# A change to a kernel

A Trainium2 kernel in raw Bass. Each change is traced through the code before it is run; then its result is given, and at the end why.

## The inputs

From the reference program:

~~~python
kernel_name = 'mk_conv_seq_d2_conv_nchw256_r2_6fe9de'
~~~

The reference program's inputs, by name, type and shape:

~~~text
x: float32 [8, 128, 32, 32]
L0_conv_norm_w: float32 [128]
L0_conv_norm_b: float32 [128]
L0_conv_wq: float32 [128, 128]
L0_conv_bq: float32 [128]
L0_conv_wk: float32 [128, 128]
L0_conv_bk: float32 [128]
L0_conv_wv: float32 [128, 128]
L0_conv_bv: float32 [128]
L0_conv_wp: float32 [128, 128]
L0_conv_bp: float32 [128]
L1_conv_w1: float32 [49, 32]
L1_conv_b1: float32 [32]
L1_conv_w2: float32 [32, 3]
L1_conv_b2: float32 [3]
L1_conv_wr: float32 [128, 128]
~~~

## The kernel

This version passes the check below. Parts that the changes do not touch are left out, as marked.

~~~python
from contextlib import ExitStack
import numpy as np
import concourse.bass as bass
from concourse import mybir
F32 = mybir.dt.float32
F32R = mybir.dt.float32r
ALU = mybir.AluOpType
ACT = mybir.ActivationFunctionType
AX = mybir.AxisListType
B, C, SIDE = 8, 128, 32
N = SIDE * SIDE
P = 128
HALF = 512
TILES = N // P
GROUPS = 16
GN_EPS = 1e-6
SCALE = float(C) ** -0.5
TAPS = 7
NK = TAPS * TAPS
KEPS = 1e-8
NZ = 7
CH = 16 * NZ
NF = (NK + 1) // 2
UA = 2 * CH + 2 * NF
UB = 4 * NZ
UR = UA + TILES * UB
UW = TILES * UA + UB
HID = 32
T_U1, T_U2, T_PR, T_EX, T_COS = 0, HALF, 2 * HALF, 2 * HALF + 2 * P, 2 * HALF + 2 * P + 2 * CH
T_END = T_COS + N
K_MID, K_LO, K_ROWS = 32, 64, 96
LO = 64
M_EYE, M_AVG, M_MASK, M_SEL = 0, P, 2 * P, 2 * P + 16
M_XY = M_SEL + K_ROWS
M_ONES = M_XY + 2
M_MEAN = M_ONES + NK
M_SELT = M_MEAN + 1
M_END = M_SELT + K_ROWS
ML_P2, ML_P = 0, 1
ML_ABS, ML_BIG = 3, 5
ML_TINY, ML_RB = 6, 7
ML_S, ML_A = 8, 10
ML_SQ, ML_N2, ML_NR = 12, 14, 15
ML_M, ML_D = 16, 17
ML_GE = 18
ML_SC, ML_SGN = 20, 22
ML_NN, ML_RN = 23, 24
ML_UV = 25
ML_LAM, ML_L2 = 27, 28
ML_E, ML_K, ML_RS = 29, 30, 31
ML_END = 32
GAM = 2 * NZ * CH
def shape_tables():
# ... lines 54 to 81 left out
    for hl in range(4):
        for w in range(SIDE):
            ana[hl * SIDE + w, TILES * UA + hl * NZ:TILES * UA + (hl + 1) * NZ] = z[w]
    syn = np.zeros((P, T_END))
    for w in range(16):
        for q in range(NZ):
            syn[w * NZ + q, T_U1 + w:T_U1 + HALF:16] = -z[:, q]
            syn[w * NZ + q, T_U2 + w * SIDE:T_U2 + (w + 1) * SIDE] = -z[:, q]
    for c in range(2):
        for hl in range(16):
            for a in range(NZ):
                for q in range(NZ):
                    v = z[16 * c + hl, a]
                    syn[hl * NZ + q, T_PR + c * P + a * NZ + q] = v
                    for half in (0, LO):
                        syn[half + a * NZ + q, T_EX + c * CH + hl * NZ + q] = -v
    for third in (0, K_MID, K_LO):
        syn[third:third + NF, T_COS:T_COS + N] = \
            np.stack([np.outer(d[a], d[b]).real.ravel() for a, b in centre])
    g1 = np.stack([np.einsum("rs,w->swr", o[a], d[b]).real.reshape(NZ, -1) for a, b in taps])
# ... lines 102 to 105 left out
    gam = np.zeros((K_ROWS, GAM + NK * NK))
    for third in (0, K_MID, K_LO):
        gam[third:third + NF] = g
    misc = np.zeros((P, M_END))
# ... lines 110 to 113 left out
    for i, (a, b) in enumerate(taps):
        for third in (0, K_MID, K_LO):
            misc[i, M_SEL + third + min(i, NK - 1 - i)] = 1
            t = b * TAPS + a
# ... lines 118 to 124 left out
def attention_filter_kernel(nc, x, norm_w, norm_b, wq, bq, wk, bk, wv, bv, wp, bp, w1, b1, w2, b2,
# ... lines 126 to 128 left out
    with ExitStack() as ctx:
        def sb(name, shape, dt=F32):
            return ctx.enter_context(nc.sbuf_tensor(name, shape, dt))
        def sem(name):
            return ctx.enter_context(nc.semaphore(name))
        X = sb("X", [P, B * N])
        T = sb("T", [P, N])
        HNH, HNL = sb("HNH", [P, N], F32R), sb("HNL", [P, N], F32R)
        QH, QL = sb("QH", [P, N], F32R), sb("QL", [P, N], F32R)
        KH, KL = sb("KH", [P, N], F32R), sb("KL", [P, N], F32R)
        VH, VL = sb("VH", [P, TILES, P], F32R), sb("VL", [P, TILES, P], F32R)
        E = sb("E", [P, 4 * N])
        ETH = sb("ETH", [P, 2 * TILES * HALF], F32R)
        ETL = sb("ETL", [P, 2 * TILES * HALF], F32R)
        XTH, XTL = sb("XTH", [P, TILES, P], F32R), sb("XTL", [P, TILES, P], F32R)
        R = sb("R", [P, B * UR])
        ANH, ANL = sb("ANH", [P, UW], F32R), sb("ANL", [P, UW], F32R)
        SYN = sb("SYN", [P, T_END])
        MISC = sb("MISC", [P, M_END])
        WRAW = E[:, 0:5 * P].rearrange("p (i c) -> p i c", i=5)
        WT = E[:, 5 * P:9 * P].rearrange("p (i c) -> p i c", i=4)
        WPT = E[:, 9 * P:10 * P]
        WH, WL = sb("WH", [P, 4, P], F32R), sb("WL", [P, 4, P], F32R)
        VEC = sb("VEC", [P, 6])
        BQS, BVP = sb("BQS", [P, 1]), sb("BVP", [P, 1])
        STAT = sb("STAT", [P, 12])
        MV = sb("MV", [P, 2])
        GM, GD, GS = sb("GM", [P, 1]), sb("GD", [P, 1]), sb("GS", [P, 1])
        GA, GB = sb("GA", [P, 1]), sb("GB", [P, 1])
        MINUS_HALF, ONE = sb("MINUS_HALF", [P, 1]), sb("ONE", [P, 1])
        UNUSED = sb("UNUSED", [P, 1])
        NMX, RS, RI = sb("NMX", [P, 2]), sb("RS", [P, 4]), sb("RI", [P, 4])
# ... lines 161 to 163 left out
        ML = sb("ML", [NK, ML_END, B])
        FR = R[:, :].rearrange("p (b u) -> p b u", b=B)[:, :, 2 * CH:2 * CH + 2 * NF]
        K = sb("K", [NK, B])
        K3 = sb("K3", [K_ROWS, 2 * B], F32R)
        PS = ctx.enter_context(nc.psum_tensor("PS", [P, 8 * HALF], F32))
        eye = MISC[:, M_EYE:M_EYE + P]
        avg = MISC[:, M_AVG:M_AVG + P]
        QI, KI, VI, RI_ = 0, 1, 2, 3
        def s_bank(t):
            return PS[:, (t % 2) * N:(t % 2 + 1) * N]
        def bank(i, n=HALF, parts=P):
            return PS[0:parts, i * HALF:i * HALF + n]
        ET_BANK, PV_BANK, MISC_BANK = 4, 6, 7
        GN1_AT, GN2_AT, W1S_AT = 256, 288, 320
        LAST_PV_BANK, LAST_U_BANK = 0, 1
        MIX_BANK = (5, 7)
        at = [0]
        def carve(n):
            a = at[0]
            at[0] += n
            return ETH[:, a:a + n], ETL[:, a:a + n]
        SYH, SYL = carve(T_END)
        RTH, RTL = carve(4 * P)
        V3 = carve(P)[0]
        VTH, VTL = carve(4 * P)
        GH, GL = carve(4 * CH)
        ZH, ZL = carve(N)
        KB = carve(P)[0]
# ... lines 192 to 194 left out
        KHAT, KX, ZF, GF = E[:, 0:N], E[:, N:2 * N], E[:, 2 * N:3 * N], E[:, 3 * N:3 * N + 4 * CH]
        RST = T[:, 0:4 * P]
        R3S = T[0:NK, 4 * P:5 * P]
        G3S = T[0:NK, 7 * P:8 * P]
        GC = T[0:CH, 5 * P:5 * P + B * 4 * NZ]
        G3C = E[0:NK, 3 * N + 4 * CH:3 * N + 4 * CH + B * NK]
        names = """
            d_x0 d_xs d_w d_w2 d_vec d_misc d_ana d_syn d_mlp d_gam d_out
            g_one p_wt v_wpt v_wt p_bvp v_bvp v_bqs a_wh v_wl a_ah g_al v_w2r p_w1s v_w1s a_root
            v_st p_gn1 p_gn2 v_gn g_gn v_t a_hh v_hl g_hl
            p_q a_qh v_ql p_k a_kh v_kl p_v a_vh v_vl
            p_s v_mx a_exp v_ri g_scl p_tr a_hi v_lo
            p_pv v_x1 g_x1 p_xt a_xh v_xl p_u a_ur
            v_m2 a_mag p_c25 v_c25 p_hid v_hid p_par v_ml v_n2 a_nr a_lam v_ex a_ex p_sum v_k p_k3 a_k3 v_k3
            g_g3z a_gam g_gam p_g v_g a_sh v_syl
            g_rst p_rt a_rth v_rtl p_r3 a_r3 v_g3s p_v3 a_v3h v_v3l v_gf a_gh v_gl p_vt a_vth v_vtl
            a_kbh p_kh a_kh2 g_kx p_z v_z a_zh g_zl p_o v_o""".split()
        s = {n: sem(n) for n in names}
        block = ctx.enter_context(nc.Block())
        def passes(hi1, lo1, hi2, lo2):
            return ((hi1, hi2), (hi1, lo2), (lo1, hi2))
        def attention(run, eng):
            run(0, True, False, True)
            with eng.Fori(1, B - 1) as b:
                run(b, True, True, True)
            run(B - 1, True, True, False)
            run(B, False, True, False)
        def synthesis(first, step, eng):
            first()
            step(0, 3)
            with eng.Fori(1, B - 3) as i:
                step(i, 3)
            for i in range(B - 3, B):
                step(i, B - 1 - i)
        def is_later(n):
            return not isinstance(n, int) or n > 0
        @block.sync
        def _(sp):
            sp.dma_start(MISC[:], misc).then_inc(s["d_misc"], 16)
            for i, w in ((0, wq), (1, wk), (4, wr)):
                sp.dma_start(WRAW[:, i, :], w).then_inc(s["d_w"], 16)
            sp.wait_ge(s["d_vec"], 16 * 6)
            sp.dma_start(R[:, 0:UW], ana).then_inc(s["d_ana"], 16)
            sp.dma_start(W1[:], w1).then_inc(s["d_mlp"], 16)
            sp.dma_start(B1[:], b1.rearrange("(c a) -> c a", a=1)).then_inc(s["d_mlp"], 16)
            sp.dma_start(W2[:], w2).then_inc(s["d_mlp"], 16)
            sp.dma_start(B2[:], b2.rearrange("(a c) -> a c", a=1).broadcast_to([NK, 3]))\
                .then_inc(s["d_mlp"], 16)
            for b in range(1, B):
                sp.dma_start(X[:, b * N:(b + 1) * N], x_v[b]).then_inc(s["d_xs"], 16)
            sp.dma_start(SYN[:], syn).then_inc(s["d_syn"], 16)
            sp.wait_ge(s["p_tr"], 2 * TILES * B)
            sp.dma_start(E[0:K_ROWS, 0:GAM + NK * NK], gam).then_inc(s["d_gam"], 16)
            with sp.Fori(0, B) as b:
                sp.wait_ge(s["v_o"], 2 * b + 2)
                sp.dma_start(out_v[:, bass.ds(b, 1), :], X[:, bass.ds(b * N, N)])\
                    .then_inc(s["d_out"], 16)
            sp.wait_ge(s["d_out"], 16 * B)
        @block.tensor
        def _(pe):
            def mm(o, a, b_, start, stop):
                return pe.matmul(o, a, b_, start=start, stop=stop)
            pe.wait_ge(s["d_misc"], 16)
            def group_norm_mean(n, bk_):
                pe.wait_ge(s["v_st"], 3 * n + 3)
                mm(bank(bk_)[:, GN1_AT:GN1_AT + 1], avg, MV[:, 0:1], True, True).then_inc(s["p_gn1"], 1)
            def group_norm_variance(n, bk_):
                pe.wait_ge(s["v_gn"], 8 * n + 3)
                mm(bank(bk_)[:, GN2_AT:GN2_AT + 1], avg, GD[:], True, True).then_inc(s["p_gn2"], 1)
            group_norm_mean(0, PV_BANK)
            pe.wait_ge(s["d_w"], 16 * 3)
            pe.wait_ge(s["d_w2"], 16 * 2)
            for slot, i in enumerate((0, 1, 3, 4)):
                ins = pe.transpose(bank(MISC_BANK)[:, slot * P:(slot + 1) * P], WRAW[:, i, :], eye)
            ins.then_inc(s["p_wt"], 1)
            group_norm_variance(0, PV_BANK)
            pe.wait_ge(s["v_wpt"], 1)
            pe.wait_ge(s["v_gn"], 4)
            pe.wait_ge(s["d_vec"], 16 * 6)
            mm(bank(PV_BANK)[:, 0:P], WRAW[:, 2, :], WPT, True, True)
            mm(bank(PV_BANK)[:, P:P + 1], WPT, VEC[:, 4:5], True, True).then_inc(s["p_bvp"], 1)
            def project(w, done, base):
                for h in range(2):
                    o = PS[:, base + h * HALF:base + (h + 1) * HALF]
                    for n, (a, r) in enumerate(passes(WH[:, w, :], WL[:, w, :],
                                                      HNH[:, h * HALF:(h + 1) * HALF],
                                                      HNL[:, h * HALF:(h + 1) * HALF])):
                        ins = mm(o, a, r, n == 0, n == 2)
                    ins.then_inc(s[done], 1)
            def scores(b, t):
                q0 = slice(t * P, (t + 1) * P)
                for n, (a, r) in enumerate(passes(QH[:, q0], QL[:, q0], KH, KL)):
                    for h in range(2):
                        ins = mm(s_bank(t)[:, h * HALF:(h + 1) * HALF], a,
                                 r[:, h * HALF:(h + 1) * HALF], n == 0, n == 2)
                ins.then_inc(s["p_s"], 1)
            def transposes(b, t):
                pe.wait_ge(s["g_scl"], TILES * b + t + 1)
                for k in range(2):
                    if is_later(b) or t > 0:
                        pe.wait_ge(s["v_lo"], 2 * (TILES * b + t) + k - 1)
                    for j in range(4):
                        c0 = (t % 4) * N + (4 * k + j) * P
                        ins = pe.transpose(bank(ET_BANK + k)[:, j * P:(j + 1) * P],
                                           E[:, c0:c0 + P], eye)
                    ins.then_inc(s["p_tr"], 1)
            def values(b, h, c, pv=PV_BANK):
                if c == 0:
                    pe.wait_ge(s["v_lo"], 16 * b + 8 * h + 8)
                    if pv == PV_BANK and (is_later(b) or h > 0):
                        pe.wait_ge(s["v_x1"], 2 * b + h)
                if h == 0 and c == 0:
                    pe.wait_ge(s["v_vl"], 2 * b + 1)
                if h == 0 and c == 2:
                    pe.wait_ge(s["v_vl"], 2 * b + 2)
                for j in (2 * c, 2 * c + 1):
                    e0 = (h * TILES + j) * HALF
                    for n, (a, r) in enumerate(passes(VH[:, j, :], VL[:, j, :],
                                                      ETH[:, e0:e0 + HALF], ETL[:, e0:e0 + HALF])):
                        ins = mm(bank(pv), a, r, j == 0 and n == 0, j == TILES - 1 and n == 2)
                if c == 3:
                    ins.then_inc(s["p_pv"], 1)
            def x1_transposes(p, h):
                pe.wait_ge(s["v_x1"], 2 * p + h + 1)
                for j in range(4):
                    c0 = h * HALF + j * P
                    ins = pe.transpose(bank(MISC_BANK)[:, j * P:(j + 1) * P], T[:, c0:c0 + P], eye)
                ins.then_inc(s["p_xt"], 1)
            def project_v(b, h):
                for j in range(4):
                    t0 = (4 * h + j) * P
                    for n, (a, r) in enumerate(passes(HNH[:, t0:t0 + P], HNL[:, t0:t0 + P],
                                                      WH[:, VI, :], WL[:, VI, :])):
                        ins = mm(bank(MISC_BANK)[:, j * P:(j + 1) * P], a, r, n == 0, n == 2)
                ins.then_inc(s["p_v"], 1)
            def in_tile(t, o):
                rows = slice(TILES * UA, UW)
                for n, (a, r) in enumerate(passes(XTH[:, t, :], XTL[:, t, :],
                                                  ANH[:, rows], ANL[:, rows])):
                    ins = mm(o[:, UA + t * UB:UA + (t + 1) * UB], a, r, n == 0, n == 2)
                return ins
            def over_tiles(t, o):
                cols = slice(t * UA, (t + 1) * UA)
                for n, (a, r) in enumerate(passes(XTH[:, t, :], XTL[:, t, :],
                                                  ANH[:, cols], ANL[:, cols])):
                    mm(o[:, 0:UA], a, r, t == 0 and n == 0, t == TILES - 1 and n == 2)
            def analysis(p):
                pe.wait_ge(s["v_xl"], 2 * p + 2)
                pe.wait_ge(s["g_al"], 1)
                for t in range(TILES // 2):
                    in_tile(t, bank(MISC_BANK))
                for t in range(TILES):
                    over_tiles(t, bank(MISC_BANK))
                for t in range(TILES // 2, TILES):
                    ins = in_tile(t, bank(MISC_BANK))
                ins.then_inc(s["p_u"], 1)
            def rt(n):
                pe.wait_ge(s["g_rst"], 2 * n + 2)
                if is_later(n):
                    pe.wait_ge(s["v_rtl"], n)
                else:
                    pe.wait_ge(s["v_lo"], 2 * TILES * B)
                for i in range(4):
                    ins = pe.transpose(bank(4)[0:CH, i * P:(i + 1) * P],
                                       RST[:, i * CH:(i + 1) * CH], eye)
                ins.then_inc(s["p_rt"], 1)
            def r3(n, after_mix=True):
                pe.wait_ge(s["v_rtl"], n + 1)
                pe.wait_ge(s["v_syl"], 1)
                if after_mix:
                    pe.wait_ge(s["v_o"], 2 * n - 3)
                m = 0
                for c in range(2):
                    w = slice(T_PR + c * P, T_PR + (c + 1) * P)
                    d_ = slice((2 + c) * P, (3 + c) * P)
                    for a, r in passes(SYH[0:CH, w], SYL[0:CH, w], RTH[0:CH, d_], RTL[0:CH, d_]):
                        ins = mm(bank(5)[:, 0:P], a, r, m == 0, m == 5)
                        m += 1
                ins.then_inc(s["p_r3"], 1)
            def v3(n):
                pe.wait_ge(s["a_r3"], n + 1)
                pe.wait_ge(s["v_g3s"], n + 1)
                mm(bank(5)[:, P:2 * P], G3S, R3S, True, True).then_inc(s["p_v3"], 1)
            def vt(n):
                pe.wait_ge(s["v_gl"], n + 1)
                for i in range(4):
                    d_ = slice(i * P, (i + 1) * P)
                    g = slice(i * CH, (i + 1) * CH)
                    jobs = list(passes(GH[0:CH, g], GL[0:CH, g], RTH[0:CH, d_], RTL[0:CH, d_]))
                    if i >= 2:
                        if i == 2:
                            pe.wait_ge(s["v_v3l"], n + 1)
                        w = slice(T_EX + (i - 2) * CH, T_EX + (i - 1) * CH)
                        jobs += [(SYH[:, w], V3), (SYL[0:NK, w], V3[0:NK, :])]
                    for m, (a, r) in enumerate(jobs):
                        ins = mm(bank(6)[0:CH, d_], a, r, m == 0, m == len(jobs) - 1)
                ins.then_inc(s["p_vt"], 1)
            def khat(n, h):
                if h == 0:
                    pe.wait_ge(s["v_syl"], 2)
                    pe.wait_ge(s["a_kbh"], n + 1)
                if is_later(n):
                    pe.wait_ge(s["a_kh2"], 2 * n + h - 1)
                w = slice(T_COS + h * HALF, T_COS + (h + 1) * HALF)
                mm(bank(2 + h), KB[0:K_ROWS, :], SYH[0:K_ROWS, w], True, True)\
                    .then_inc(s["p_kh"], 1)
            def z(b, h):
                pe.wait_ge(s["v_vtl"], b + 1)
                jobs = []
                d_ = slice((2 + h) * P, (3 + h) * P)
                for a, r in passes(VTH[0:CH, d_], VTL[0:CH, d_], SYH[0:CH, T_U2:T_U2 + HALF],
                                   SYL[0:CH, T_U2:T_U2 + HALF]):
                    jobs.append((bank(h), a, r))
                w = slice(T_U1 + h * 256, T_U1 + (h + 1) * 256)
                grid = bank(h).rearrange("c (h w) -> c h w", w=SIDE)
                for i in range(2):
                    d_ = slice(i * P, (i + 1) * P)
                    for a, r in passes(VTH[0:CH, d_], VTL[0:CH, d_], SYH[0:CH, w], SYL[0:CH, w]):
                        jobs.append((grid[:, :, 16 * i:16 * (i + 1)], a,
                                     r.rearrange("c (h w) -> c h w", w=16)))
                for m, (o, a, r) in enumerate(jobs):
                    ins = mm(o, a, r, m == 0, m == len(jobs) - 1)
                ins.then_inc(s["p_z"], 1)
            def mix(b, h):
                pe.wait_ge(s["g_zl"], 2 * b + h + 1)
                if is_later(b):
                    pe.wait_ge(s["v_o"], 2 * b + h - 1)
                d_ = slice(h * HALF, (h + 1) * HALF)
                for m, (a, r) in enumerate(passes(WH[:, RI_, :], WL[:, RI_, :], ZH[:, d_], ZL[:, d_])):
                    ins = mm(bank(MIX_BANK[h]), a, r, m == 0, m == 2)
                ins.then_inc(s["p_o"], 1)
            def image(b, cur, prev, nxt):
                p = b - 1
                if prev:
                    transposes(p, 6)
                if cur:
                    if prev:
                        pe.wait_ge(s["v_hl"], 2)
                        pe.wait_ge(s["g_hl"], b)
                        pe.wait_ge(s["a_exp"], TILES * b - 1)
                    else:
                        pe.wait_ge(s["v_wl"], 1)
                        pe.wait_ge(s["v_hl"], 1)
                    project(QI, "p_q", 0)
                    if prev:
                        pe.wait_ge(s["a_exp"], TILES * b)
                    project(KI, "p_k", N)
                for t in range(TILES):
                    if cur:
                        if t == 0:
                            if prev:
                                values(p, 0, 2)
                            else:
                                project_v(0, 0)
                            pe.wait_ge(s["v_kl"], 2 * b + 2)
                        if t >= 2:
                            pe.wait_ge(s["a_exp"], TILES * b + t - 1)
                        scores(b, t)
                        if t >= 2:
                            transposes(b, t - 2)
                        if nxt and t == 4:
                            group_norm_variance(b + 1, MISC_BANK)
                    if prev:
                        if t == 0 and not cur:
                            values(p, 0, 2)
                        if t == 1:
                            transposes(p, 7)
                            values(p, 0, 3)
                        pv = PV_BANK if cur else LAST_PV_BANK
                        if t == 2:
                            values(p, 1, 0, pv=pv)
                            pe.wait_ge(s["a_ur"], b)
                            x1_transposes(p, 0)
                        if t == 3:
                            values(p, 1, 1, pv=pv)
                            if nxt:
                                pe.wait_ge(s["v_xl"], 2 * p + 1)
                                group_norm_mean(b + 1, MISC_BANK)
                        if t == 4:
                            values(p, 1, 2, pv=pv)
                        if t == 5:
                            if not cur:
                                rt(0)
                            values(p, 1, 3, pv=pv)
                    if cur:
                        if not prev and t == 1:
                            pe.wait_ge(s["v_vl"], 1)
                            project_v(0, 1)
                        if not prev and t == 3:
                            pe.wait_ge(s["v_vl"], 2)
                            group_norm_mean(1, MISC_BANK)
                        if prev and t == 4:
                            if nxt:
                                pe.wait_ge(s["v_gn"], 8 * b + 12)
                            else:
                                pe.wait_ge(s["v_xl"], 2 * p + 1)
                            project_v(b, 0)
                        if prev and t == 5:
                            pe.wait_ge(s["v_vl"], 2 * b + 1)
                            project_v(b, 1)
                    if t == 6 and not cur:
                        o = bank(LAST_U_BANK)
                        pe.wait_ge(s["v_xl"], 2 * p + 1)
                        for k in range(TILES // 2):
                            in_tile(k, o)
                        x1_transposes(p, 1)
                        for k in range(TILES):
                            if k == TILES // 2:
                                pe.wait_ge(s["v_xl"], 2 * p + 2)
                            over_tiles(k, o)
                        for k in range(TILES // 2, TILES):
                            ins = in_tile(k, o)
                        ins.then_inc(s["p_u"], 1)
                        r3(0, False)
                    if t == 6 and cur:
                        if prev:
                            pe.wait_ge(s["v_vl"], 2 * b + 2)
                            x1_transposes(p, 1)
                        else:
                            pe.wait_ge(s["d_mlp"], 16 * 4)
                            mm(bank(PV_BANK)[0:NF, W1S_AT:W1S_AT + HID],
                               MISC[0:NK, M_SEL:M_SEL + NF], W1[:], True, True)\
                                .then_inc(s["p_w1s"], 1)
                            pe.wait_ge(s["v_w1s"], 1)
                        values(b, 0, 0)
                    if t == 7 and cur:
                        if prev:
                            analysis(p)
                        values(b, 0, 1)
            attention(image, pe)
            A, D = bank(6), bank(7)
            pe.wait_ge(s["a_mag"], 1)
            for b in range(B):
                ins = mm(A[0:NF, b:b + 1], R[:, b * UR + 2 * CH + NF:b * UR + UA],
                         MISC[:, M_MEAN:M_MEAN + 1], True, True)
            ins.then_inc(s["p_c25"], 1)
            pe.wait_ge(s["v_c25"], 1)
            mm(D[0:HID, 0:B], W1S[:], C25[:], True, True).then_inc(s["p_hid"], 1)
            pe.wait_ge(s["v_hid"], 1)
            pe.wait_ge(s["v_w2r"], 1)
            for j in range(3):
                ins = mm(A[0:NK, 32 + j * B:32 + (j + 1) * B], W2R[:, j, :], HIDV[:], True, True)
            ins.then_inc(s["p_par"], 1)
            def kernel_and_borders():
                pe.wait_ge(s["a_ex"], 1)
                mm(A[0:NK, 64:64 + B], MISC[0:NK, M_ONES:M_ONES + NK], ML[:, ML_K, :], True, True)\
                    .then_inc(s["p_sum"], 1)
                pe.wait_ge(s["v_k"], 1)
                for g, w in enumerate((M_SEL, M_SELT)):
                    ins = mm(A[0:K_ROWS, 96 + g * B:96 + (g + 1) * B], MISC[0:NK, w:w + K_ROWS],
                             K[:], True, True)
                ins.then_inc(s["p_k3"], 1)
                pe.wait_ge(s["v_k3"], 1)
                pe.wait_ge(s["a_r3"], 1)
                pe.wait_ge(s["g_gam"], 1)
                for i in range(2 * NZ):
                    ins = mm(bank(5)[0:CH, i * 2 * B:(i + 1) * 2 * B],
                             GAMR[:, i * CH:(i + 1) * CH], K3[:], True, True)
                ins.then_inc(s["p_g"], 1)
                pe.wait_ge(s["g_gam"], 2)
                for i in range(NK):
                    ins = mm(bank(4)[0:NK, i * B:(i + 1) * B], GAM3R[:, i * NK:(i + 1) * NK],
                             K3[:, 0:B], True, True)
                ins.then_inc(s["p_g"], 1)
            def first():
                kernel_and_borders()
                khat(0, 0)
                khat(0, 1)
                pe.wait_ge(s["v_g"], 3)
                v3(0)
                vt(0)
                rt(1)
# ... lines 567 to 582 left out
        def _(act):
# ... lines 584 to 594 left out
            def hn_hi(b):
                act.wait_ge(s["v_t"], b + 1)
                act.activation(HNH[:], T[:], ACT.Copy).then_inc(s["a_hh"], 1)
# ... lines 598 to 601 left out
            def project_hi(dst, base, bias, done, out_sem, b):
                for h in range(2):
                    act.wait_ge(s[done], 2 * b + h + 1)
                    act.activation(dst[:, h * HALF:(h + 1) * HALF],
                                   PS[:, base + h * HALF:base + (h + 1) * HALF], ACT.Identity,
                                   bias=bias).then_inc(s[out_sem], 1)
            def exp(b, t):
                act.wait_ge(s["v_mx"], TILES * b + t + 1)
                act.activation(E[:, (t % 4) * N:(t % 4 + 1) * N], s_bank(t), ACT.Exp,
                               bias=NMX[:, t % 2:t % 2 + 1],
                               accum_out=RS[:, t % 4:t % 4 + 1]).then_inc(s["a_exp"], 1)
            def et_hi(b, t):
                h, i = t // 4, t % 4
                et = ETH[:, :].rearrange("p (h j n) -> p h j n", h=2, j=TILES)
                for k in range(2):
                    act.wait_ge(s["p_tr"], 2 * (TILES * b + t) + k + 1)
                    act.activation(et[:, h, 4 * k:4 * k + 4, i * P:(i + 1) * P],
                                   bank(ET_BANK + k).rearrange("p (j n) -> p j n", j=4),
                                   ACT.Copy).then_inc(s["a_hi"], 1)
            def misc_hi(dst, done, n, out_sem):
                act.wait_ge(s[done], n)
                act.activation(dst, bank(MISC_BANK).rearrange("p (j n) -> p j n", j=4), ACT.Copy)\
                    .then_inc(s[out_sem], 1)
            def k_hi(n):
                if is_later(n):
                    act.wait_ge(s["p_kh"], 2 * n)
                else:
                    act.wait_ge(s["v_k3"], 1)
                act.activation(KB[0:K_ROWS, :], K3[:, bass.ds(n, 1)].bitcast(F32)
                               .broadcast_to([K_ROWS, P]), ACT.Copy).then_inc(s["a_kbh"], 1)
            def g_hi(n):
                act.wait_ge(s["v_gf"], n + 1)
                if is_later(n):
                    act.wait_ge(s["p_vt"], n)
                act.activation(GH[0:CH, :], GF[0:CH, :], ACT.Copy).then_inc(s["a_gh"], 1)
            def khat_copy(n, h):
                act.wait_ge(s["p_kh"], 2 * n + h + 1)
                if is_later(n):
                    act.wait_ge(s["g_kx"], 2 * n + h - 1)
                act.activation(KHAT[:, h * HALF:(h + 1) * HALF], bank(2 + h), ACT.Copy)\
                    .then_inc(s["a_kh2"], 1)
            def copy(dst, src, done, n, out_sem):
                act.wait_ge(s[done], n)
                act.activation(dst, src, ACT.Copy).then_inc(s[out_sem], 1)
            def z_hi(b, h):
                d_ = slice(h * HALF, (h + 1) * HALF)
                copy(ZH[:, d_], ZF[:, d_], "v_z", 2 * b + h + 1, "a_zh")
            def rt_hi(n):
                copy(RTH[0:CH, :], bank(4, HALF, CH), "p_rt", n + 1, "a_rth")
            def r3_copy(n):
                copy(R3S, bank(5, P, NK), "p_r3", n + 1, "a_r3")
            def v3_hi(n):
                copy(V3, bank(5)[:, P:2 * P], "p_v3", n + 1, "a_v3h")
            def vt_hi(n):
                copy(VTH[0:CH, :], bank(6, HALF, CH), "p_vt", n + 1, "a_vth")
            def image(b, cur, prev, nxt):
# ... lines 658 to 661 left out
                if cur:
                    if not prev:
                        act.wait_ge(s["v_bqs"], 1)
                    project_hi(QH, 0, BQS[:, 0:1], "p_q", "a_qh", b)
                    project_hi(KH, N, VEC[:, 3:4], "p_k", "a_kh", b)
                for t in range(TILES):
                    if prev and t == 0:
# ... lines 669 to 679 left out
                    if prev:
                        if t == 2 and not cur:
                            act.wait_ge(s["d_syn"], 16)
                            act.wait_ge(s["p_pv"], 2 * p + 1)
                            act.activation(SYH, SYN[:], ACT.Copy).then_inc(s["a_sh"], 1)
                        if t == 5 and not cur:
                            rt_hi(0)
# ... lines 687 to 710 left out
            def roots():
                act.wait_ge(s["v_n2"], 1)
                act.activation(ML[:, ML_NR, :], ML[:, ML_N2, :], ACT.Sqrt).then_inc(s["a_nr"], 1)
                act.activation(ML[:, ML_LAM, :], ML[:, ML_P2, :], ACT.Exp).then_inc(s["a_lam"], 1)
                act.activation(GAM3R, GAM3S, ACT.Copy).then_inc(s["a_gam"], 1)
# ... lines 716 to 750 left out
        def _(dve):
            TT, TS, STT = dve.tensor_tensor, dve.tensor_scalar, dve.scalar_tensor_tensor
            def stats(n):
                for h in range(2):
                    dve.bn_stats(STAT[:, 6 * h:6 * h + 6], X[:, bass.ds(n * N + h * HALF, HALF)])\
                        .then_inc(s["v_st"], 1)
                dve.wait_ge(s["v_st"], 3 * n + 2)
            def stats_end():
                dve.bn_aggr(MV[:], STAT[:]).then_inc(s["v_st"], 1)
            def group_norm_a(n, bk_):
                dve.wait_ge(s["p_gn1"], n + 1)
                TT(GM[:], bank(bk_)[:, GN1_AT:GN1_AT + 1], MV[:, 0:1], ALU.subtract).then_inc(s["v_gn"], 1)
                dve.wait_ge(s["v_gn"], 8 * n + 1)
                TT(GS[:], GM[:], GM[:], ALU.mult).then_inc(s["v_gn"], 1)
                dve.wait_ge(s["v_gn"], 8 * n + 2)
                TT(GD[:], GS[:], MV[:, 1:2], ALU.add).then_inc(s["v_gn"], 1)
            def group_norm_b(n, bk_):
                dve.wait_ge(s["p_gn2"], n + 1)
                TS(GS[:], bank(bk_)[:, GN2_AT:GN2_AT + 1], GN_EPS, None, ALU.add).then_inc(s["v_gn"], 1)
            def group_norm_c(n):
                dve.wait_ge(s["g_gn"], n + 1)
                TS(GA[:], GD[:], VEC[:, 0:1], None, ALU.mult).then_inc(s["v_gn"], 1)
                TT(GS[:], GM[:], MV[:, 0:1], ALU.add).then_inc(s["v_gn"], 1)
                dve.wait_ge(s["v_gn"], 8 * n + 6)
                TT(GS[:], GS[:], GA[:], ALU.mult).then_inc(s["v_gn"], 1)
                dve.wait_ge(s["v_gn"], 8 * n + 7)
                TS(GB[:], GS[:], -1.0, VEC[:, 1:2], ALU.mult, ALU.add).then_inc(s["v_gn"], 1)
                dve.wait_ge(s["v_gn"], 8 * n + 8)
# ... lines 779 to 795 left out
            def hn(b):
                TS(T[:], X[:, bass.ds(b * N, N)], GA[:], GB[:],
                   ALU.mult, ALU.add).then_inc(s["v_t"], 1)
            hn(0)
            dve.wait_ge(s["a_wh"], 1)
            TT(WL[:], WT, WH[:].bitcast(F32), ALU.subtract).then_inc(s["v_wl"], 1)
            def hn_lo(b):
                dve.wait_ge(s["a_hh"], b + 1)
                TT(HNL[:], T[:], HNH[:].bitcast(F32), ALU.subtract).then_inc(s["v_hl"], 1)
            hn_lo(0)
            dve.wait_ge(s["v_bvp"], 1)
            def project_lo(dst, hi, base, bias, done, out_sem, b):
                for h in range(2):
                    d_ = slice(h * HALF, (h + 1) * HALF)
                    dve.wait_ge(s[done], 2 * b + h + 1)
                    STT(out=dst[:, d_], in0=PS[:, base + h * HALF:base + (h + 1) * HALF],
                        scalar=bias, in1=hi[:, d_].bitcast(F32), op0=ALU.add, op1=ALU.subtract)\
                        .then_inc(s[out_sem], 1)
            def row_max(b, t):
                dve.wait_ge(s["p_s"], TILES * b + t + 1)
                dve.tensor_reduce(NMX[:, t % 2:t % 2 + 1], s_bank(t), AX.X, ALU.max, negate=True)\
                    .then_inc(s["v_mx"], 1)
            def row_sum(b, t):
                dve.wait_ge(s["a_exp"], TILES * b + t + 1)
                dve.reciprocal(RI[:, t % 4:t % 4 + 1], RS[:, t % 4:t % 4 + 1])\
                    .then_inc(s["v_ri"], 1)
            def et_lo(b, t):
                h, i = t // 4, t % 4
                etl, eth = (e[:, :].rearrange("p (h j n) -> p h j n", h=2, j=TILES)
                            for e in (ETL, ETH))
                for k in range(2):
                    dve.wait_ge(s["a_hi"], 2 * (TILES * b + t) + k + 1)
                    part = (slice(None), h, slice(4 * k, 4 * k + 4), slice(i * P, (i + 1) * P))
                    TT(etl[part], bank(ET_BANK + k).rearrange("p (j n) -> p j n", j=4),
                       eth[part].bitcast(F32), ALU.subtract).then_inc(s["v_lo"], 1)
            def misc_lo(lo, hi, done, n, out_sem):
                dve.wait_ge(s[done], n)
                TT(lo, bank(MISC_BANK).rearrange("p (j n) -> p j n", j=4), hi.bitcast(F32),
                   ALU.subtract).then_inc(s[out_sem], 1)
            def residual(p, h, pv=PV_BANK):
                dve.wait_ge(s["p_pv"], 2 * p + h + 1)
                STT(out=T[:, h * HALF:(h + 1) * HALF], in0=bank(pv), scalar=BVP[:, 0:1],
                    in1=X[:, bass.ds(p * N + h * HALF, HALF)], op0=ALU.add, op1=ALU.add)\
                    .then_inc(s["v_x1"], 1)
            def lo(dst, full, hi, done, n, out_sem):
                dve.wait_ge(s[done], n)
                TT(dst, full, hi.bitcast(F32), ALU.subtract).then_inc(s[out_sem], 1)
            def g_full(n):
                if is_later(n):
                    dve.wait_ge(s["v_gl"], n)
                gc = GC[:, bass.ds(n * 4 * NZ, 4 * NZ)]
                TT(GF[0:CH, :].rearrange("p (c w q) -> p c w q", c=4, w=16),
                   gc.rearrange("p (c a q) -> p c a q", c=4, a=1).broadcast_to([CH, 4, 16, NZ]),
                   MISC[0:CH, M_MASK:M_MASK + 16].rearrange("p (c w q) -> p c w q", c=1, q=1)
                   .broadcast_to([CH, 4, 16, NZ]), ALU.mult).then_inc(s["v_gf"], 1)
            def g3_copy(n):
                if is_later(n):
                    dve.wait_ge(s["p_v3"], n)
                dve.tensor_copy(G3S.rearrange("p (s c) -> p s c", s=2)[:, :, 0:NK],
                                G3C[:, bass.ds(n * NK, NK)].rearrange("p (s c) -> p s c", s=1)
                                .broadcast_to([NK, 2, NK])).then_inc(s["v_g3s"], 1)
            def g_lo(n):
                dve.wait_ge(s["v_gf"], n + 1)
                lo(GL[0:CH, :], GF[0:CH, :], GH[0:CH, :], "a_gh", n + 1, "v_gl")
            def rt_lo(n):
                lo(RTL[0:CH, :], bank(4, HALF, CH), RTH[0:CH, :], "a_rth", n + 1, "v_rtl")
            def v3_lo(n):
                lo(V3[LO:P, :], bank(5)[LO:P, P:2 * P], V3[LO:P, :], "a_v3h", n + 1, "v_v3l")
            def vt_lo(n):
                lo(VTL[0:CH, :], bank(6, HALF, CH), VTH[0:CH, :], "a_vth", n + 1, "v_vtl")
            def z_sum(b, h):
                d_ = slice(h * HALF, (h + 1) * HALF)
                dve.wait_ge(s["p_z"], 2 * b + h + 1)
                dve.wait_ge(s["g_kx"], 2 * b + h + 1)
                if is_later(b):
                    dve.wait_ge(s["g_zl"], 2 * b + h - 1)
                TT(ZF[:, d_], bank(h), KX[:, d_], ALU.add).then_inc(s["v_z"], 1)
            def result(b, h):
                dve.wait_ge(s["p_o"], 2 * b + h + 1)
                xs = X[:, bass.ds(b * N + h * HALF, HALF)]
                TT(xs, bank(MIX_BANK[h]), xs, ALU.add).then_inc(s["v_o"], 1)
            def image(b, cur, prev, nxt):
                p = b - 1
                if cur:
                    project_lo(QL, QH, 0, BQS[:, 0:1], "a_qh", "v_ql", b)
                    project_lo(KL, KH, N, VEC[:, 3:4], "a_kh", "v_kl", b)
                for t in range(TILES):
                    if prev and t == 0:
                        et_lo(p, 6)
                    if nxt and t == 4:
                        group_norm_a(b + 1, MISC_BANK)
                    if not prev and t == 0:
                        misc_lo(VL[:, 0:4, :], VH[:, 0:4, :], "a_vh", 1, "v_vl")
                    if cur:
                        row_max(b, t)
                    if nxt and t == 4:
                        group_norm_b(b + 1, MISC_BANK)
                    if prev and t == 1:
                        et_lo(p, 7)
                    if cur and t >= 2:
                        et_lo(b, t - 2)
                    if cur:
                        if nxt and prev and t == TILES - 1:
                            dve.wait_ge(s["g_x1"], 2 * p + 2)
                            dve.wait_ge(s["p_xt"], 2 * p + 2)
                            hn(b + 1)
                        if not prev and t == TILES - 2:
                            hn_lo(1)
                        if nxt and t == 2:
                            dve.wait_ge(s["d_xs"], 16 * (B - 1))
                            stats(b + 1)
                        if prev and t == 1:
                            residual(p, 0)
                        row_sum(b, t)
                        if nxt:
                            if t == 2:
                                stats_end()
                            if t == 5:
                                group_norm_c(b + 1)
                                if not prev:
                                    hn(1)
                    if prev:
                        if t == 1 and not cur:
                            residual(p, 0)
                            if True:
                                dve.wait_ge(s["a_sh"], 1)
                                TT(SYL[:, 0:T_COS], SYN[:, 0:T_COS],
                                   SYH[:, 0:T_COS].bitcast(F32), ALU.subtract)\
                                    .then_inc(s["v_syl"], 1)
                                mid = SYH[K_MID:K_LO, T_COS:T_END]
                                TT(mid, SYN[K_MID:K_LO, T_COS:T_END], mid.bitcast(F32),
                                   ALU.subtract).then_inc(s["v_syl"], 1)
                        if t == 2:
                            misc_lo(XTL[:, 0:4, :], XTH[:, 0:4, :], "a_xh", 2 * p + 1, "v_xl")
                        if t == 5:
                            if not cur:
                                rt_lo(0)
                            residual(p, 1, PV_BANK if cur else LAST_PV_BANK)
                    if cur:
                        if prev and t == 4:
                            misc_lo(VL[:, 0:4, :], VH[:, 0:4, :], "a_vh", 2 * b + 1, "v_vl")
                        if t == (5 if prev else 1):
                            misc_lo(VL[:, 4:8, :], VH[:, 4:8, :], "a_vh", 2 * b + 2, "v_vl")
                        if t == 5 and not prev:
                            dve.wait_ge(s["d_mlp"], 16 * 4)
                            dve.tensor_copy(W2R[:], W2[:, :].rearrange("p (j a) -> p j a", a=1)
                                            .broadcast_to([HID, 3, NK])).then_inc(s["v_w2r"], 1)
                            dve.wait_ge(s["p_w1s"], 1)
                            dve.tensor_copy(W1S[:], bank(PV_BANK)[0:NF, W1S_AT:W1S_AT + HID])\
                                    .then_inc(s["v_w1s"], 1)
                    if prev and t == 6:
                        misc_lo(XTL[:, 4:8, :], XTH[:, 4:8, :], "a_xh", 2 * p + 2, "v_xl")
            attention(image, dve)
            A, D = bank(6), bank(7)
            dve.wait_ge(s["a_ur"], B + 1)
            TT(FR, FR, FR, ALU.mult).then_inc(s["v_m2"], 1)
            dve.wait_ge(s["v_m2"], 1)
            TT(FR[:, :, 0:NF], FR[:, :, 0:NF], FR[:, :, NF:2 * NF], ALU.add)\
                .then_inc(s["v_m2"], 1)
            dve.wait_ge(s["p_c25"], 1)
            dve.tensor_copy(C25[:], A[0:NF, 0:B]).then_inc(s["v_c25"], 1)
            dve.wait_ge(s["p_hid"], 1)
            TS(HIDV[:], D[0:HID, 0:B], B1[:, 0:1], 0.0, ALU.add, ALU.max).then_inc(s["v_hid"], 1)
            ml = [0]
            def small(ins):
                ml[0] += 1
                ins.then_inc(s["v_ml"], 1)
            def settle():
                dve.wait_ge(s["v_ml"], ml[0])
            def m(i, n=1):
                return ML[:, i:i + n, :]
            def wide(i, n):
                return m(i).broadcast_to([NK, n, B])
            def params():
                dve.wait_ge(s["p_par"], 1)
                for j, row in enumerate((ML_P, ML_P + 1, ML_P2)):
                    small(TS(ML[:, row, :], A[0:NK, 32 + j * B:32 + (j + 1) * B], B2[:, j:j + 1],
                             None, ALU.add))
                settle()
            def mlp_kernel():
                small(STT(out=m(ML_ABS, 2), in0=m(ML_P, 2), scalar=-1.0, in1=m(ML_P, 2),
                          op0=ALU.mult, op1=ALU.max))
                settle()
                small(TT(m(ML_BIG), m(ML_ABS), m(ML_ABS + 1), ALU.max))
                settle()
                small(TS(m(ML_TINY), m(ML_BIG), 1e-36, None, ALU.is_lt))
                small(TS(m(ML_RB), m(ML_BIG), 1e-36, None, ALU.max))
                settle()
                small(dve.reciprocal(m(ML_RB), m(ML_RB)))
                settle()
                small(TT(m(ML_S, 4), m(ML_P, 4), wide(ML_RB, 4), ALU.mult))
                settle()
                p1 = ML[:, ML_S + 1:ML_S + 4:2, :]
                small(TT(p1, p1, wide(ML_TINY, 2), ALU.add))
                settle()
                small(TT(m(ML_SQ, 2), m(ML_S, 2), m(ML_S, 2), ALU.mult))
                settle()
                TT(m(ML_N2), m(ML_SQ), m(ML_SQ + 1), ALU.add).then_inc(s["v_n2"], 1)
                small(TS(m(ML_GE), m(ML_S + 1), 0.0, None, ALU.is_lt))
                small(TS(m(ML_GE + 1), m(ML_S + 1), 0.0, None, ALU.is_ge))
                small(TS(m(ML_SGN), m(ML_S), 0.0, None, ALU.is_ge))
                settle()
                small(TS(m(ML_SGN), m(ML_SGN), 2.0, -1.0, ALU.mult, ALU.add))
                dve.wait_ge(s["a_nr"], 1)
                small(TT(m(ML_M), m(ML_A + 1), m(ML_NR), ALU.add))
                settle()
                small(TT(m(ML_D), m(ML_M), m(ML_A), ALU.subtract))
                small(TT(m(ML_NN), m(ML_M), m(ML_M), ALU.mult))
                settle()
# ... lines 1005 to 1017 left out
                small(STT(out=m(ML_UV), in0=m(ML_SC + 1), scalar=y_, in1=m(ML_UV), op0=ALU.mult,
                          op1=ALU.subtract))
                small(STT(out=m(ML_UV + 1), in0=m(ML_SC), scalar=y_, in1=m(ML_UV + 1),
                          op0=ALU.mult, op1=ALU.add))
# ... lines 1022 to 1038 left out
                TT(K[:], ML[:, ML_K, :], ML[:, ML_RS, :], ALU.mult).then_inc(s["v_k"], 1)
                lo(K3[K_LO:K_ROWS, :], A[K_LO:K_ROWS, 96:96 + 2 * B], K3[K_LO:K_ROWS, :],
                   "a_k3", 1, "v_k3")
            def g_columns():
                dve.wait_ge(s["p_g"], 1)
                for g in range(2):
                    dve.tensor_copy(GC.rearrange("p (b c) -> p c b", b=B)
                                    [:, g * 2 * NZ:(g + 1) * 2 * NZ, :],
                                    bank(5)[0:CH, 0:4 * NZ * B]
                                    .rearrange("p (c b) -> p c b", b=2 * B)
                                    [:, :, g * B:(g + 1) * B]).then_inc(s["v_g"], 1)
                dve.wait_ge(s["v_g"], 2)
                dve.wait_ge(s["g_gam"], 2)
            def g3_columns():
                dve.wait_ge(s["p_g"], 2)
                dve.tensor_copy(G3C.rearrange("p (b c) -> p c b", b=B),
                                bank(4)[0:NK, 0:NK * B].rearrange("p (c b) -> p c b", b=B))\
                    .then_inc(s["v_g"], 1)
                dve.wait_ge(s["v_g"], 3)
                dve.wait_ge(s["g_g3z"], 1)
# ... lines 1059 to 1089 left out
        def _(pool):
            TT = pool.tensor_tensor
# ... lines 1092 to 1095 left out
            def rstd(n):
                pool.wait_ge(s["v_gn"], 8 * n + 4)
                TT(GD[:], GS[:], MINUS_HALF[:], ALU.pow).then_inc(s["g_gn"], 1)
            def hn_lo(b):
                pool.wait_ge(s["a_hh"], b + 1)
                TT(HNL[:], T[:], HNH[:].bitcast(F32), ALU.subtract).then_inc(s["g_hl"], 1)
            rstd(0)
            pool.wait_ge(s["a_ah"], 1)
            TT(ANL[:], R[:, 0:UW], ANH[:].bitcast(F32), ALU.subtract).then_inc(s["g_al"], 1)
            def scale(b, t):
                pool.wait_ge(s["v_ri"], TILES * b + t + 1)
                e = E[:, (t % 4) * N:(t % 4 + 1) * N]
                TT(e, e, RI[:, t % 4:t % 4 + 1].broadcast_to([P, N]), ALU.mult)\
                    .then_inc(s["g_scl"], 1)
            def keep_x1(p, h):
                pool.wait_ge(s["v_x1"], 2 * p + h + 1)
                pool.tensor_copy(X[:, bass.ds(p * N + h * HALF, HALF)],
                                 T[:, h * HALF:(h + 1) * HALF]).then_inc(s["g_x1"], 1)
            def rst(n):
                if is_later(n):
                    pool.wait_ge(s["p_rt"], n)
                else:
                    pool.wait_ge(s["p_xt"], 2 * B - 1)
                    pool.wait_ge(s["g_x1"], 2 * B - 1)
                pool.tensor_copy(RST[:, 0:2 * CH], R[:, bass.ds(n * UR, 2 * CH)])\
                    .then_inc(s["g_rst"], 1)
                pool.tensor_copy(RST[:, 2 * CH:4 * CH], R[:, bass.ds(n * UR + UA, 2 * CH)])\
                    .then_inc(s["g_rst"], 1)
            def k_x1(n, h):
                d_ = slice(h * HALF, (h + 1) * HALF)
                pool.wait_ge(s["a_kh2"], 2 * n + h + 1)
                if is_later(n):
                    pool.wait_ge(s["v_z"], 2 * n + h - 1)
                TT(KX[:, d_], KHAT[:, d_], X[:, bass.ds(n * N + h * HALF, HALF)], ALU.mult)\
                    .then_inc(s["g_kx"], 1)
            def z_lo(b, h):
                d_ = slice(h * HALF, (h + 1) * HALF)
                pool.wait_ge(s["a_zh"], 2 * b + h + 1)
                TT(ZL[:, d_], ZF[:, d_], ZH[:, d_].bitcast(F32), ALU.subtract)\
                    .then_inc(s["g_zl"], 1)
            def image(b, cur, prev, nxt):
# ... lines 1137 to 1154 left out
            for n, (full, part) in enumerate(((GAMS, GAMR), (GAM3S, GAM3R))):
# ... lines 1156 to 1158 left out
                else:
                    pool.wait_ge(s["g_gam"], n)
                mid = part[K_MID:K_LO, :]
                TT(mid, full[K_MID:K_LO, :], mid.bitcast(F32), ALU.subtract)\
                    .then_inc(s["g_gam"], 1)
            pool.wait_ge(s["g_gam"], 2)
            def first():
                rst(1)
                k_x1(0, 0)
                k_x1(0, 1)
                rst(2)
            def step(i, more):
                z_lo(i, 0)
                z_lo(i, 1)
                if more:
                    k_x1(i + 1, 0)
                    k_x1(i + 1, 1)
                if more > 2:
                    rst(i + 3)
            synthesis(first, step, pool)
_ORDER = ["x", "L0_conv_norm_w", "L0_conv_norm_b", "L0_conv_wq", "L0_conv_bq", "L0_conv_wk",
          "L0_conv_bk", "L0_conv_wv", "L0_conv_bv", "L0_conv_wp", "L0_conv_bp", "L1_conv_w1",
          "L1_conv_b1", "L1_conv_w2", "L1_conv_b2", "L1_conv_wr"]
def kernel(**inputs):
# ... lines 1183 to 1188 left out
    for name, a in named:
        arrays[f"in_{name}"] = a
        args.append(nc.dram_tensor(f"in_{name}", a.shape, mybir.dt.from_np(a.dtype),
                                   kind="ExternalInput").ap())
    out = nc.dram_tensor("out_0", (B, C, SIDE, SIDE), F32, kind="ExternalOutput").ap()
# ... lines 1194 to 1197 left out
~~~

## The check

Each version is built for the chip and then run in the instruction-level simulator with its race detector on. The run must end, and the outputs must be finite and agree with the reference within bounds. A version can fail by a data race, a semaphore race, a deadlock, NaN or inf, wrong values, a read of memory that it has not written, or a refusal by the build. The simulator fills memory that was never written with NaN and refuses most reads of bytes that still belong to an earlier tile.

## Change 1, to the kernel above

~~~diff
--- before.py
+++ after.py
@@ -284,6 +284,10 @@
             def scores(b, t):
                 q0 = slice(t * P, (t + 1) * P)
                 for n, (a, r) in enumerate(passes(QH[:, q0], QL[:, q0], KH, KL)):
+                    if t == 0 and n == 0:
+                        pe.wait_ge(s["a_kh"], 2 * b + 2)
+                    if t == 0 and n == 1:
+                        pe.wait_ge(s["v_kl"], 2 * b + 2)
                     for h in range(2):
                         ins = mm(s_bank(t)[:, h * HALF:(h + 1) * HALF], a,
                                  r[:, h * HALF:(h + 1) * HALF], n == 0, n == 2)
@@ -446,7 +450,6 @@
                                 values(p, 0, 2)
                             else:
                                 project_v(0, 0)
-                            pe.wait_ge(s["v_kl"], 2 * b + 2)
                         if t >= 2:
                             pe.wait_ge(s["a_exp"], TILES * b + t - 1)
                         scores(b, t)
@@ -917,14 +920,13 @@
                     if prev:
                         if t == 1 and not cur:
                             residual(p, 0)
-                            if True:
-                                dve.wait_ge(s["a_sh"], 1)
-                                TT(SYL[:, 0:T_COS], SYN[:, 0:T_COS],
-                                   SYH[:, 0:T_COS].bitcast(F32), ALU.subtract)\
-                                    .then_inc(s["v_syl"], 1)
-                                mid = SYH[K_MID:K_LO, T_COS:T_END]
-                                TT(mid, SYN[K_MID:K_LO, T_COS:T_END], mid.bitcast(F32),
-                                   ALU.subtract).then_inc(s["v_syl"], 1)
+                            dve.wait_ge(s["a_sh"], 1)
+                            TT(SYL[:, 0:T_COS], SYN[:, 0:T_COS],
+                               SYH[:, 0:T_COS].bitcast(F32), ALU.subtract)\
+                                .then_inc(s["v_syl"], 1)
+                            mid = SYH[K_MID:K_LO, T_COS:T_END]
+                            TT(mid, SYN[K_MID:K_LO, T_COS:T_END], mid.bitcast(F32),
+                               ALU.subtract).then_inc(s["v_syl"], 1)
                         if t == 2:
                             misc_lo(XTL[:, 0:4, :], XTH[:, 0:4, :], "a_xh", 2 * p + 1, "v_xl")
                         if t == 5:
~~~

### Trace

1. The diff, hunk by hunk.
 - `scores(b, t)`: at t == 0, pass n == 0 gains `pe.wait_ge(s["a_kh"], 2 * b + 2)` and pass n == 1 gains `pe.wait_ge(s["v_kl"], 2 * b + 2)`. It touches QH, QL, KH, KL, `s_bank(0)` = PS[:, 0:1024] = banks 0 and 1, and semaphores a_kh and v_kl.
 - PE `image`: the `v_kl >= 2 * b + 2` wait before `scores(b, t)` at t == 0 is removed.
 - DVE `image`: `if True:` is dropped and its body dedented. It touches SYL, SYH, a_sh and v_syl.

2. Third hunk. `if True:` always ran its body. The new body sits at the level of `residual(p, 0)`, still under `if t == 1 and not cur`. The instructions, their order, the wait `a_sh >= 1` and the two v_syl increments are the same. It is inert.

3. Pass order in `scores`. `passes(QH, QL, KH, KL)` yields (QH,KH), (QH,KL), (QL,KH). The operand needs are:
 - n = 0: QH and KH.
 - n = 1: KL as well.
 - n = 2: QL as well.

4. Are the SBUF inputs of n = 0 ready? ACT runs `project_hi(QH, 0, ..., "a_qh", b)` and then `project_hi(KH, N, ..., "a_kh", b)`. Each gives two increments per image, so a_kh reaches 2b+2 when the second K half is written: 2 at b=0, 8 at b=3, 16 at b=7. The ACT queue is strict FIFO, and the QH writes precede the KH ones on it. KH and QH are therefore complete when the wait passes.

5. Are the inputs of n = 1 and n = 2 ready? DVE runs `project_lo(QL, ...)` and then `project_lo(KL, ...)`, each giving two increments per image. v_kl = 2b+2 means both KL halves are written, and QL lies earlier on the same strict FIFO queue. The wait sits before the n = 1 matmuls and n = 2 follows it, so reads of KL and QL are covered.

6. What else did the removed wait order? It stood before the first write into banks 0 and 1. What do those banks hold at that moment? `project(QI, "p_q", 0)` has base 0, so its outputs are PS[:, 0:512] and PS[:, 512:1024], exactly banks 0 and 1. K goes to base N = 1024, banks 2 and 3.
 The Q projection has two readers:
 - ACT: `act.activation(dst[:, ...], PS[:, base + h * HALF:...], ACT.Identity, ...)`, signalled on a_qh.
 - DVE: `STT(out=dst[:, d_], in0=PS[:, base + h * HALF:base + (h + 1) * HALF], ..., in1=hi[:, d_]...)`, signalled on v_ql.

7. Is the ACT read finished before the n = 0 write? a_kh = 2b+2 lies after both Q reads on ACT. Yes.

8. Is the DVE read of banks 0 and 1 finished before the n = 0 write? The question is whether a_kh = 2b+2 implies v_ql = 2b+2.
 - ACT between QH half 0 and KH half 1 waits only on `s[done]`, which is p_q and p_k. Both loops are printed back to back with nothing between.
 - p_k comes from PE's `project(KI, "p_k", N)`. Before it PE waits only `a_exp >= TILES * b` in the prev case, and nothing in the b=0 case.
 - a_exp = 8b belongs to image b-1 and is older than `project_hi` of image b.
 The chain from DVE's QL reads to a_kh is therefore empty.

9. Could PE itself pass a wait that covers it between `project` and `scores(b, 0)`?
 - b=0: `project_v(0, 0)` is called and contains no wait. It writes MISC bank 7.
 - b=1..7: `values(p, 0, 2)` waits `v_vl >= 2 * p + 2`, since h == 0 and c == 2. That value is 2b. Both of its increments for image p come inside DVE's image p, before `project_lo` of image b.
 - The c == 0 waits in `values` do not run for c = 2.
 - The `t >= 2` a_exp wait is not reached at t = 0.
 None of these lies after the QL reads. The printed PE code never waits on v_ql between them. The omitted ACT lines 658 to 661 stand before `project_hi`, and QL needs a_qh from `project_hi`, so a wait placed there could not cover this image's QL reads.

10. Trip by trip.
 - b=0: PE writes Q to banks 0 and 1 and K to banks 2 and 3. ACT raises a_qh 1, 2 and a_kh 1, 2. PE, on a_kh = 2, issues `mm(s_bank(0)[:, 0:512], QH[:, 0:128], KH[:, 0:512], start=True)` into bank 0 and its partner into bank 1. DVE has been free to start `QL` half 0 after a_qh = 1 and half 1 after a_qh = 2, but nothing bounds when it ends.
 - b=3: the same with a_kh = 8. DVE also enters the image after the previous t = 7 work: `hn(b + 1)`, waiting g_x1 and p_xt, then `row_sum`, so it may lag.
 - b=7: the same with a_kh = 16.

11. Does normal timing close it? By the Trainium skill's VectorE page, PSUM reads cost about 120 + FD cycles at 0.96 GHz, so two halves of 512 take near 1.3 µs. ACT's four halves take about 2.3 µs. On a smooth run the DVE reads may well end first, but that is duration and not a dependency. The engines are unsynchronised apart from semaphores.

12. Severity of the overlap. The Trainium skill's PSUM page says that TensorE writing and VectorE reading one bank × quadrant at once raises `PSUM_COLLISION`, and asks for semaphore guarding by bank. A late DVE read would also see score data in place of Q and give a wrong QL.

13. Other banks. `scores(b, 1)` writes banks 2 and 3, which DVE reads for KL. PE has passed v_kl = 2b+2 inside `scores(b, 0)` by then, so this pair stays ordered. Banks 0 and 1 at t = 2 follow the a_exp wait and are also after v_kl.

14. Deadlock? a_kh needs p_k, which is issued earlier on PE. v_kl needs a_kh and a_qh. `row_max` waits on p_s after `project_lo`. There is no cycle. Both semaphores only grow, and their producers are single queues, so neither wait can be met by a different increment. The n = 0 group starts in both banks before the n = 1 wait and nothing else writes them in between, so accumulation is intact.

15. Weighing. The operand reads are correctly staged, but the old wait also guarded a write-after-read on banks 0 and 1. The new a_kh wait does not order DVE's QL reads against PE's first score matmuls, in every image. The forecast is a report from the race detector on PS banks 0/1 between `project_lo(QL, ...)` and `scores(b, 0)`. Wrong values would be only a possible later consequence.

Verdict before the run: it fails with a data race (chance of passing: 6 in 100).

### Result

The version failed with a data race.

~~~text
PsumBankConflict: PSUM bank conflict (core 0): PE WRITE(PS) and the earlier DVE READ(PS) both use PSUM bank 0, partitions 0-31, and nothing orders them: the earlier instruction is DVE instruction #22 and engine PE is only synchronized with DVE instructions through #21.
Prior Instruction I-2123 : DVE TensorScalarPtr wait:S[a_qh]>=1 out=[dt.float32r@QL_set:[[1024, 128], [1, 512]]] in=[dt.float32@PS_set:[[4096, 128], [1, 512]], dt.float32@BQS_set:[[1, 128], [1, 1]], dt.float32@QH_set:[[1024, 128], [1, 512]]] op0=AluOpType.add reverse0=False op1=AluOpType.subtract reverse1=False apply_transpose=False is_tensor_scalar_addr=False is_scalar_tensor_tensor=True is_tensor_tensor_scan=False negate_second_output=False  update:S[v_ql]++1
Current Instruction I-141 :  PE Matmult wait:S[a_kh]>=2 out=[dt.float32@PS_set:[[4096, 128], [1, 512]]] in=[dt.float32r@KH_set:[[1024, 128], [1, 512]], dt.float32r@QH_set:[[1024, 128], [1, 128]]] start_tensor_calc=True stop_tensor_calc=False tile_size=(128, 128) tile_position=(0, 0) 
~~~

## Trying a fix

Step 8 found this fault: DVE #22 is the b = 0 half-0 QL read of bank 0, behind `a_qh` >= 1, while PE's matmul holds only `a_kh` >= 2 and knows DVE through #21. The repair can supply `v_ql` >= 2b+2 before pass 0, covering both banks.

~~~diff
--- before.py
+++ after.py
@@ -287,4 +287,5 @@
                     if t == 0 and n == 0:
                         pe.wait_ge(s["a_kh"], 2 * b + 2)
+                        pe.wait_ge(s["v_ql"], 2 * b + 2)
                     if t == 0 and n == 1:
                         pe.wait_ge(s["v_kl"], 2 * b + 2)
~~~

Both QL instructions of an image raise `v_ql`, so 2b+2 puts their reads of banks 0 and 1 before the first score matmuls. The K readers stay covered by `v_kl` before pass 1. The next `v_ql` increments need `p_q` from a later projection on PE, so the count cannot run ahead, and QL needs nothing that PE issues after the wait, so no cycle forms. The remaining risk is an unseen use of `v_ql` in the left-out lines. Chance of passing: 95 in 100.

The patched version passed the check.

The run confirms that waiting on `v_ql` before pass 0 removes the reported conflict and that no other fault shows; the patched version was not run on a chip. The patch cures the fault. It gives up only the overlap of pass 0 with the QL reads, while pass 0 may still precede the KL writes. Waiting for 2b+1 before the first half and 2b+2 before the second would also order both banks.

## Why change 1 failed

The rule comes from the message and the PSUM page: two engines on one bank and quadrant need ordering. Before the change the `v_kl` wait gave it, because the QL instructions precede the KL ones on DVE's strict FIFO queue. A run on the chip can go wrong: the PSUM page says an overlap raises `PSUM_COLLISION` and can corrupt the read. Whether the timing makes them overlap is not run.

The trace in hindsight. Step 8 decided it: nothing connects DVE's QL reads to `a_kh`. Steps 6 and 9 supplied the bank reuse and excluded other PE waits.

One statement is false as worded. Step 8 says that before the K projection PE waits "only `a_exp >= TILES * b`" and "nothing in the b=0 case". Ahead of `project(QI, ...)` PE also waits at b = 0 for `v_wl >= 1` and `v_hl >= 1`, and later for `v_hl >= 2`, `g_hl >= b` and `a_exp >= TILES * b - 1`. All of these stand before the QL reads, so the finding holds.

The result settles step 11's doubt: the checker judges order, not duration. Step 9 touched left-out ACT lines but gave a printed reason why they could not help. The patched version passed with QL's order supplied and `v_kl` still waited for only at pass 1, which agrees with steps 5 and 13.

To carry over. When a semaphore wait is split or moved so that a matmul starts earlier, check the matmul's output banks as well as its inputs: every earlier access by another engine to the same PSUM bank and quadrant must be ordered before the matmul's write, by the new wait or by another dependency.
